# A change to a kernel

A Trainium2 kernel in raw Bass. Each change is traced through the code before it is run; then its result is given, and at the end why.

## The inputs

The reference program's inputs, by name, type and shape:

~~~text
x: float32 [16, 128, 512]
ctx_1024: float32 [16, 128, 256]
fside_BxSx2_0: float32 [16, 128, 2]
L0_xattn_Wq: float32 [512, 512]
L0_xattn_Wkv: float32 [256, 1024]
L0_xattn_Wout: float32 [512, 512]
L0_xattn_bout: float32 [512]
L0_ffn_gate_w: float32 [16, 512]
L0_ffn_bias: float32 [16]
L0_ffn_shared_w1: float32 [352, 512]
L0_ffn_shared_w3: float32 [352, 512]
L0_ffn_shared_w2: float32 [512, 352]
L0_ffn_w1: float32 [16, 352, 512]
L0_ffn_w3: float32 [16, 352, 512]
L0_ffn_w2: float32 [16, 512, 352]
~~~

## The kernel

This version passes the check below. Parts that the changes do not touch are left out, as marked.

~~~python
from contextlib import ExitStack
from math import pi
import concourse.bass as bass
from concourse import mybir
F32 = mybir.dt.float32
F16 = mybir.dt.float16
U32 = mybir.dt.uint32
I32 = mybir.dt.int32
ACT = mybir.ActivationFunctionType
ALU = mybir.AluOpType
AX_X = mybir.AxisListType.X
P = 128
B = 16
DIM, CTX_DIM = 512, 256
KC, KCC = DIM // P, CTX_DIM // P
HEADS, HD = 32, 16
PAIRS = HEADS // 2
STACK = 4 * HD
VW = HD + 1
CH = 4
NCH = HEADS // CH
HALF = HEADS // 2
RING = 4
PLACED = 8
SUB = 2
# ... lines 26 to 28 left out
INNER = 352
W13 = 2 * INNER
ICH = [(0, P), (P, P), (2 * P, INNER - 2 * P)]
T = B * P
GROUPS = B * TOPK
LEAST = (T * TOPK) // (SUB * P)
TILES = LEAST + E - 1
SUBS = SUB * TILES
SHARED = B // SUB
EPS = 1e-5
SCALE = HD ** -0.5
W_SCALE = 2.0 ** 8
ROUND = float(3 << 22)
class TileSems:
    def __init__(self, sem):
        self.xe_loaded = [sem(f"xe_loaded{n}") for n in range(2)]
        self.xe_gathered = [sem(f"xe_gathered{n}") for n in range(2)]
        self.xeT_done = sem("xeT_done")
# ... lines 47 to 55 left out
        self.y_ready = sem("y_ready")
def build(nc, x, ctxT, pos, wq, wkv, wo, bout, gateT, gbias, s13, s2, e13, e2, out):
    with ExitStack() as stack:
        def sb(name, shape, dt=F32):
            return stack.enter_context(nc.sbuf_tensor(name, shape, dt))
# ... lines 61 to 64 left out
        xn2_dram = nc.dram_tensor("xn2_dram", [T, 2 * DIM], F16, kind="Internal").ap()
# ... lines 66 to 70 left out
        parts = used_twice[:, 12 * DIM:16 * DIM].bitcast(F16).rearrange("p (h k) -> p h k", k=STACK)
# ... lines 72 to 78 left out
        before = sb("before", [P, P], F16)
        ones16 = sb("ones16", [P, P], F16)
        carrier_dve, carrier_pool = sb("carrier_dve", [P, 1]), sb("carrier_pool", [P, 2 * SUB + 1])
        minus_half = sb("minus_half", [P, 1])
# ... lines 83 to 101 left out
        prob = sb("prob", [P, RING, CH * P])
        phi = sb("phi", [P, RING, CH * P], F16)
# ... lines 104 to 117 left out
        mask16 = sb("mask16", [P, GROUPS, E], F16)
# ... lines 119 to 130 left out
        token_no = sb("token_no", [P, GROUPS])
        row_no = sb("row_no", [P, P])
        spare_no = sb("spare_no", [P, SUBS])
        gate_hi = sb("gate_hi", [P, GROUPS], F16)
# ... lines 135 to 140 stand in the diff
        gate_lo_at = used_twice[:, 4 * DIM:4 * DIM + GROUPS * SUBS // 2].bitcast(F16).rearrange("p (g t) -> p g t", t=SUBS)
        tile_no = sb("tile_no", [P, SUBS])
        tile_cmp = sb("tile_cmp", [P, TILES, E])
        tile_expert = sb("tile_expert", [P, TILES])
# ... lines 145 to 147 left out
        from_rows = sb("from_rows", [P, SUBS], U32)
        to_rows = sb("to_rows", [P, SUBS], U32)
        w13 = sb("w13", [P, 2, KC, W13])
        w2 = sb("w2", [P, 2, len(ICH), DIM])
        wq_in = w13[:, 0].rearrange("p c n -> p (c n)")[:, 0:KC * DIM].rearrange("p (c n) -> p c n", c=KC)
        wkv_in = w13[:, 1].rearrange("p c n -> p (c n)")[:, 0:KCC * 2 * DIM].rearrange("p (c n) -> p c n", c=KCC)
        wo_in = w2[:].rearrange("p b c n -> p (b c n)")[:, 0:KC * DIM].rearrange("p (c n) -> p c n", c=KC)
        from_at = sb("from_at", [P, 2, SUB], U32)
        to_at = sb("to_at", [P, 2, SUB], U32)
        W2N = len(ICH) * DIM
        each = 2 * (KC * W13 + W2N) // 2
        def split_in(words):
            at = words.bitcast(F16)
            return (at[:, 0:2 * KC * W13].rearrange("p (a c n) -> p a c n", a=2, c=KC),
                    at[:, 2 * KC * W13:].rearrange("p (a c n) -> p a c n", a=2, c=len(ICH)))
        split = {0: split_in(used_twice[:, 0:each]), 1: split_in(used_twice[:, each:2 * each]),
                 "shared": split_in(used_twice_too[:, 0:each])}
        xe = sb("xe", [P, 2, 2, DIM], F16)
        xeT = sb("xeT", [P, 2, 2, KC, P], F16)
# ... lines 167 to 174 stand in the diff
        p_st32 = ps("p_st", [P, 512])
        p_st = p_st32[:].bitcast(F16).rearrange("p (n t) -> p n t", t=P)
        p_sc = [ps(f"p_sc{n}", [P, CH * P]) for n in range(2)]
        p_pv = ps("p_pv", [P, 512])
        pv = p_pv[:, 0:HALF * VW].rearrange("p (h d) -> p h d", d=VW)
        p_xT = p_tr[:].rearrange("p c t -> p (c t)").bitcast(F16).rearrange("p (a c t) -> p a c t", a=2, t=P)
        p_g, p_u, p_hT = p_qk[:, 0:INNER], p_qk[:, DIM:DIM + INNER], p_v[:, 0:len(ICH) * P]
        p_y = p_sc
# ... lines 183 to 200 left out
        shifted = sem("shifted"); exp_ready = sem("exp_ready")
        phi_ready = sem("phi_ready"); plo_ready = sem("plo_ready")
        pv_done = sem("pv_done"); recip_ready = sem("recip_ready"); attn_ready = sem("attn_ready")
# ... lines 204 to 207 left out
        xn2_stored = sem("xn2_stored"); gate_done = sem("gate_done"); logits_kept = sem("logits_kept")
        gate_exp = sem("gate_exp"); route = sem("route"); masks_ready = sem("masks_ready")
        counted = sem("counted"); experts_known = sem("experts_known"); slots_known = sem("slots_known")
        gates_known = sem("gates_known")
        placed = sem("placed"); table_made = sem("table_made"); table_ready = sem("table_ready")
        w13_loaded = [sem(f"w13_loaded{n}") for n in range(2)]
        w2_loaded = [sem(f"w2_loaded{n}") for n in range(2)]
        from_copied = sem("from_copied"); to_copied = sem("to_copied")
        hi13 = sem("hi13"); lo13 = sem("lo13")
        hi2 = sem("hi2"); lo2 = sem("lo2")
        sems = TileSems(sem)
        out_stored = sem("out_stored"); y_added = sem("y_added")
        x_t = x.rearrange("b p d -> p b d")
        block = stack.enter_context(nc.Block())
        def later(b, n):
            return not isinstance(b, int) or b >= n
        def pipeline(body, eng, first, last, loop_from, loops, ahead=()):
            def step(b, par):
                def on(d, part, *args):
                    if isinstance(b, int) and b + d == 0 and part in ahead:
                        return
                    if not isinstance(b, int) or 0 <= b + d < B:
                        part(b + d, (par + d) % 2, *args)
                body(b, on)
            for b in range(first, loop_from):
                step(b, b % 2)
            with eng.Fori(0, loops) as r:
                for u in range(2):
                    step(r * 2 + (loop_from + u), (loop_from + u) % 2)
            for b in range(loop_from + 2 * loops, last + 1):
                step(b, b % 2)
        def tile_count(eng):
            eng.wait_ge(experts_known, 3)
            return eng.value_load(tiles_in_use[0:1, 0:1], min_val=LEAST, max_val=TILES)
        def pairs(body, eng, ahead=None):
            kinds = ["shared"] * SHARED + ["routed"] * TILES + [None] * 2
            def two(r, base):
                for u in range(2):
                    args = r * 2 + (base + u), u, ["routed"] * 3
                    if ahead:
                        ahead(*args)
                    body(*args)
            def one_if_used(j, *args):
                if ahead and args[-1][2]:
                    with eng.If(count > j + (1 - SHARED)):
                        ahead(j, *args)
                body(j, *args)
            def some_if_used(pairs_of):
                first, rest = pairs_of[0], pairs_of[1:]
                with eng.If(count > first[0] - SHARED):
                    one_if_used(*first)
                    if rest:
                        some_if_used(rest)
            for j in range(SHARED + 2):
                if ahead:
                    ahead(j, j % 2, kinds[j:j + 3])
                body(j, j % 2, kinds[j:j + 3])
            with eng.Fori(0, (LEAST - 4) // 2) as r:
                two(r, SHARED + 2)
            count = tile_count(eng)
            done = SHARED + LEAST - 2
# ... lines 269 to 274 stand in the diff
        @block.sync
        def _(sp):
            sp.nop().then_inc(xn2_stored, 16)
# ... lines 278 to 289 left out
            def store_xn2(b, par):
                sp.wait_ge(xn2_lo, b + 1)
                sp.wait_ge(xn2_stored, b * 16 + 16)
                sp.dma_start(xn2_dram[bass.ds(b * P, P)], xn2_parts[:, par].rearrange("p a d -> p (a d)")).then_inc(xn2_stored, 16)
            def load_ctx(b, half):
                if later(b, 2):
                    sp.wait_ge(ctx_lo, b - 1)
                sp.wait_ge(ctx_loaded, b * 16)
                sp.dma_start(ctx_sb[:, half], ctxT[bass.ds(b, 1)].rearrange("o (c p) t -> p (o c) t", p=P)).then_inc(ctx_loaded, 16)
            def step(b, on):
                on(4, load_ctx)
                if isinstance(b, int) and b == B:
                    sp.wait_ge(xn2_stored, 3 * 16)
                    for n in range(2):
                        sp.dma_start(xe[:, n].rearrange("p a d -> p (a d)"), xn2_dram[n * P:(n + 1) * P]).then_inc(sems.xe_loaded[n], 16)
# ... lines 305 to 307 left out
            sp.wait_ge(w_lo, KCC + 2 * KC)
            sp.dma_start(w13[:, 0], s13.rearrange("(c p) n -> p c n", p=P)).then_inc(w_shared, 16)
            sp.dma_start(w2[:, 0, 0:2, :], s2[0:2 * P].rearrange("(c p) n -> p c n", p=P)).then_inc(w_shared, 16)
            sp.dma_start(w2[0:ICH[2][1], 0, 2, :], s2[2 * P:INNER]).then_inc(w_shared, 16)
            pipeline(step, sp, 0, B, 2, (B - 6) // 2)
            sp.wait_ge(xn2_stored, B * 16 + 16)
            def expert_of(j, kept):
# ... lines 315 to 343 stand in the diff
            pairs(pair, sp, ahead=ahead)
            sp.wait_ge(out_stored, (B + 1) * 16)
        @block.tensor
        def _(pe):
            def transpose_rows(rows, done):
                for c in range(KC):
                    mm = pe.transpose(p_tr[:, c, :], rows[:, c * P:(c + 1) * P], ident[:])
                mm.then_inc(done, 1)
            def xn_transpose(b, par):
                pe.wait_ge(ln1_step, b * 4 + 4)
                if later(b, 1):
                    pe.wait_ge(xnT_lo, b)
                if later(b, 3):
# ... lines 357 to 364 left out
            def project_q(b, par, c):
                if c == 0:
# ... lines 367 to 369 left out
                    else:
                        pe.wait_ge(w_lo, KCC + KC)
# ... lines 372 to 394 left out
            def stack_transpose(b, par, g):
                if g == 0:
                    pe.wait_ge(parts_ready, b * 3 + 3)
                    if later(b, 1):
# ... lines 399 to 405 left out
                for n in range(8):
                    h = g % 2 * HEADS + 2 * (8 * (g // 2) + n)
                    mm = pe.transpose(p_st[:, n, :], parts[:, h:h + 2, :].rearrange("p h k -> p (h k)"), ident16[:])
                mm.then_inc(st_done, 1)
            def scores(b, par, c):
# ... lines 411 to 413 left out
                if c == NCH // 2:
                    pe.wait_ge(qT_ready, b * 2 + 2)
                    pe.wait_ge(kT_ready[1], b * 2 + 2)
# ... lines 417 to 423 stand in the diff
                                   kT[:, pair].rearrange("p a t -> p (a t)"), start=True, stop=True)
                mm.then_inc(scored, 1)
            def negmax_transpose(b, par):
                pe.wait_ge(max_ready, b * NCH + NCH)
                pe.wait_ge(kT_ready[1], b * 2 + 2)
                pe.transpose(p_st[:, 0, :], negmax[:], ident16[:]).then_inc(negT_done, 1)
            def shifted_scores(b, par, c):
# ... lines 431 to 437 stand in the diff
                    pe.matmul(to, kT[:, h // 2, h % 2, :], qT[:, h // 2, :], start=True, stop=False)
                    mm = pe.matmul(to, ident16[:, h:h + 1].broadcast_to([P, P]), negmaxT[:], start=False, stop=True)
                mm.then_inc(shifted, 1)
            def weigh_values(b, par, c):
                if c == 0:
                    pe.wait_ge(vlo_ready, b + 1)
                    if later(b, 1):
                        pe.wait_ge(attn_ready, b * 2)
                if c == NCH // 2:
                    pe.wait_ge(attn_ready, b * 2 + 1)
                pe.wait_ge(plo_ready, b * NCH + c + 1)
                for n in range(CH):
                    h = CH * c + n
                    to = pv[:, h % HALF, :]
                    w_hi, w_lo = (t[:, c % RING, n * P:(n + 1) * P] for t in (phi, plo))
# ... lines 453 to 455 left out
                mm.then_inc(pv_done, 1)
# ... lines 457 to 463 left out
            def project_out(b, par, c):
                if c == 0:
                    pe.wait_ge(attnT_lo, b + 1)
                    if not later(b, 1):
                        pe.wait_ge(w_lo, KCC + 2 * KC)
# ... lines 469 to 536 left out
            def rows_transpose(n, u, j, kind):
                if kind == "shared":
                    pe.wait_ge(sems.xe_loaded[u], j * 16 + 16)
                else:
                    pe.wait_ge(sems.xe_gathered[u], (j - (SHARED - 1)) * 16)
# ... lines 542 to 544 left out
                mm.then_inc(sems.xeT_done, 1)
            def gate_up(n, u, j, par, kind):
                pe.wait_ge(sems.xeT_ready, n + 1)
                if kind == "routed":
                    pe.wait_ge(lo13, split_no(j) * KC)
                w = split["shared" if kind == "shared" else par][0]
                for p_out, at, done in ((p_g, 0, sems.g_done), (p_u, INNER, sems.u_done)):
# ... lines 552 to 555 left out
                    mm.then_inc(done, 1)
            def hidden_transpose(n):
                pe.wait_ge(sems.hidden_ready, n + 1)
                for c in range(len(ICH)):
                    mm = pe.transpose(p_hT[:, c * P:(c + 1) * P], hidden[:, c * P:(c + 1) * P], ident[:])
                mm.then_inc(sems.hT_done, 1)
            def down(n, u, j, par, kind):
                pe.wait_ge(sems.hT_hi, n + 1)
                pe.wait_ge(sems.hT_lo, n + 1)
                if later(n, 2):
                    pe.wait_ge(sems.y_ready, n - 1)
                if kind == "routed":
                    pe.wait_ge(lo2, split_no(j) * len(ICH))
# ... lines 569 to 573 left out
                mm.then_inc(sems.y_done, 1)
            def count():
# ... lines 576 to 591 left out
            def pair(j, par, kinds):
                for u in range(SUB):
                    n = j * SUB + u
                    hidden_transpose(n)
                    if u == 0:
                        gate_up(n + 1, 1, j, par, kinds[0])
                    elif kinds[1]:
                        gate_up(n + 1, 0, j + 1, 1 - par, kinds[1])
                    if kinds[1]:
                        rows_transpose(n + 2, u, j + 1, kinds[1])
                    down(n, u, j, par, kinds[0])
                    if kinds[0] == "shared":
                        if n == COUNTED:
                            count()
                        if n == TABLED:
                            place()
# ... lines 608 to 611 left out
            pe.wait_ge(sems.xeT_ready, 1)
            rows_transpose(1, 1, 0, "shared")
            pe.wait_ge(lo13, KC)
            pe.wait_ge(lo2, len(ICH))
# ... lines 616 to 618 left out
        def _(act):
# ... lines 620 to 624 left out
            def q_copy(b, par):
# ... lines 626 to 629 left out
                act.activation(qk[:, 0:DIM], p_qk[:, 0:DIM], ACT.Copy, scale=1 / W_SCALE).then_inc(q_ready, 1)
            def k_copy(b, par):
# ... lines 632 to 635 left out
                act.activation(qk[:, DIM:2 * DIM], p_qk[:, DIM:2 * DIM], ACT.Copy, scale=1 / W_SCALE).then_inc(k_ready, 1)
            def vhi_copy(b, par):
                act.wait_ge(v_done, b + 1)
                if later(b, 2):
                    act.wait_ge(pv_done, b * NCH - NCH)
                act.activation(vhi[:, par, :, 0:HD], p_v[:].rearrange("p (h d) -> p h d", d=HD), ACT.Copy, scale=1 / W_SCALE).then_inc(vhi_ready, 1)
            def hi_copy(b, par):
                act.wait_ge(rot_step, b * 2 + 2)
                if later(b, 1):
                    act.wait_ge(st_done, b * 4)
                act.copy(parts[:, :, 0:HD], rot[:].rearrange("p (h d) -> p h d", d=HD)).then_inc(hi_ready, 1)
            def qT_copy(b, par, half):
                act.wait_ge(st_done, b * 4 + (2 * half + 1))
                if later(b, 1):
                    act.wait_ge(shifted, b * NCH)
# ... lines 651 to 654 left out
                    rows = slice(a * STACK, (a + 1) * STACK)
                    act.copy(kT[rows, 8:16, a, :], p_st[rows]).then_inc(kT_ready[1], 1)
            def exp(b, par, c):
                act.wait_ge(shifted, b * NCH + c + 1)
# ... lines 659 to 664 stand in the diff
                    act.wait_ge(wo_done, b)
                act.copy(attnT[:, 0], p_tr[:]).then_inc(attnT_hi, 1)
            def xn2T_copy(b, par):
                act.wait_ge(xn2T_done, b + 1)
                act.copy(xn2T[:], p_tr[:]).then_inc(xn2T_ready, 1)
            def xn2_high(b, par):
                act.wait_ge(ln2_step, b * 5 + 5)
                if later(b, 1):
                    act.wait_ge(xn2_stored, b * 16)
                act.copy(xn2_parts[:, par, 0], xn2[:, par]).then_inc(xn2_hi, 1)
            def ctx_high(b, par):
                act.wait_ge(ctx_loaded, b * 16 + 16)
                if later(b, 2):
# ... lines 678 to 680 left out
            def weights_high(to, rows, chunks, loaded):
                act.wait_ge(loaded, 16)
                for c in range(chunks):
                    act.activation(to[:, 0, c], rows[:, c], ACT.Copy, scale=W_SCALE).then_inc(w_hi, 1)
            def split_shared():
                act.wait_ge(w_shared, 3 * 16)
                act.wait_ge(shifted, B * NCH)
                for c in range(KC):
                    act.activation(split["shared"][0][:, 0, c], w13[:, 0, c], ACT.Copy, scale=W_SCALE).then_inc(hi13, 1)
                for c, (i, k) in enumerate(ICH):
                    act.activation(split["shared"][1][0:k, 0, c], w2[0:k, 0, c], ACT.Copy, scale=W_SCALE).then_inc(hi2, 1)
            def keep_logits(b, par):
                act.wait_ge(gate_done, b + 1)
                act.copy(logits[:, bass.ds(b, 1), :], p_tr[:, 0:1, 0:E]).then_inc(logits_kept, 1)
# ... lines 695 to 702 left out
            def step(b, on):
# ... lines 704 to 726 left out
                if isinstance(b, int) and b == -2:
                    weights_high(wo16, wo_in, KC, w_o)
            pipeline(step, act, -3, B, 2, (B - 5) // 2, ahead=[ctx_high, xnT_copy])
            act.wait_ge(logits_kept, B)
            act.activation(score[:], logits[:], ACT.Exp, scale=-1.0).then_inc(gate_exp, 1)
            def xeT_copy(n, u):
                act.wait_ge(sems.xeT_done, n + 1)
                if later(n, 2):
                    act.wait_ge(sems.u_done, n - 1)
                act.copy(xeT[:, u], p_xT).then_inc(sems.xeT_ready, 1)
            def gate_act(n):
                act.wait_ge(sems.g_done, n + 1)
                if later(n, 1):
                    act.wait_ge(sems.hidden_ready, n)
                act.activation(act_g[:], p_g, ACT.Silu, scale=1 / W_SCALE).then_inc(sems.act_ready, 1)
            def hT_high(n):
                act.wait_ge(sems.hT_done, n + 1)
                if later(n, 1):
                    act.wait_ge(sems.y_done, n)
                act.copy(hiddenT[:, 0], p_hT.rearrange("p (c t) -> p c t", t=P)).then_inc(sems.hT_hi, 1)
            def w13_high(j, par, c):
# ... lines 748 to 754 stand in the diff
                if c == 0:
                    act.wait_ge(w2_loaded[par], (j - SHARED - par) * 16 + 32)
                    act.wait_ge(sems.y_done, (j - 1) * SUB)
                k = ICH[c][1]
                act.activation(split[par][1][0:k, 0, c], w2[0:k, par, c], ACT.Copy, scale=W_SCALE).then_inc(hi2, 1)
# ... lines 760 to 762 left out
            def pair(j, par, kinds):
                n = j * SUB
                split_next = kinds[1] == "routed"
                hT_high(n)
                if split_next:
                    w13_high(j + 1, 1 - par, 0)
                    w13_high(j + 1, 1 - par, 1)
                gate_act(n + 1)
                if split_next:
                    w13_high(j + 1, 1 - par, 2)
                    w13_high(j + 1, 1 - par, 3)
                if kinds[1]:
                    xeT_copy(n + 2, 0)
                hT_high(n + 1)
                if split_next:
                    w2_high(j + 1, 1 - par, 0)
                    w2_high(j + 1, 1 - par, 1)
                if kinds[1]:
                    gate_act(n + 2)
                if split_next:
                    w2_high(j + 1, 1 - par, 2)
                if kinds[1]:
                    xeT_copy(n + 3, 1)
            pairs(pair, act)
        @block.vector
        def _(dve):
            def ln(step, per, at, b, rows, stats, mv, rstd_ready, rstd, to, part):
                base = b * per + at
                if part == "stats":
                    dve.bn_stats(stats[:], rows).then_inc(step, 1)
                    dve.wait_ge(step, base + 1)
                    dve.memset(carrier_dve[:], 0.0)
                    dve.bn_aggr(mv[:], stats[:]).then_inc(step, 1)
                    dve.wait_ge(step, base + 2)
                    dve.tensor_scalar(mv[:, 1:2], mv[:, 1:2], EPS, None, ALU.add).then_inc(step, 1)
                else:
                    dve.wait_ge(rstd_ready, b + 1)
                    dve.tensor_scalar(to, rows, mv[:, 0:1], rstd[:, 0:1], ALU.subtract, ALU.mult).then_inc(step, 1)
# ... lines 801 to 827 left out
            def weights_low(to, rows, chunks, before_them):
                for c in range(chunks):
                    dve.wait_ge(w_hi, before_them + c + 1)
                    dve.scalar_tensor_tensor(to[:, 1, c], rows[:, c], W_SCALE, to[:, 0, c], ALU.mult, ALU.subtract).then_inc(w_lo, 1)
            def residual(b, par):
                dve.wait_ge(wo_done, b + 1)
                dve.wait_ge(bias_added, b + 1)
                dve.scalar_tensor_tensor(row(b), p_v[:], 1 / W_SCALE, row(b), ALU.mult, ALU.add).then_inc(ln2_step, 1)
            def vlo_make(b, par):
                dve.wait_ge(vhi_ready, b + 1)
                dve.scalar_tensor_tensor(vlo[:, par, :, 0:HD], p_v[:].rearrange("p (h d) -> p h d", d=HD), 1 / W_SCALE,
                                         vhi[:, par, :, 0:HD], ALU.mult, ALU.subtract).then_inc(vlo_ready, 1)
            def rotate_cos(b, par):
# ... lines 841 to 845 left out
                dve.tensor_tensor(rot[:].rearrange("p (h d) -> p h d", d=HD), qk[:].rearrange("p (h d) -> p h d", d=HD), c, ALU.mult).then_inc(rot_step, 1)
            def rotate_add(b, par):
                dve.wait_ge(rot_step, b * 2 + 1)
                dve.wait_ge(swapped, b * 2 + 2)
                dve.tensor_tensor(rot[:], rot[:], swp[:], ALU.add).then_inc(rot_step, 1)
            def parts_double(b, par):
                dve.wait_ge(lo_ready, b + 1)
                q, k = parts[:, 0:HEADS], parts[:, HEADS:2 * HEADS]
# ... lines 854 to 861 left out
            def row_max(b, par, c):
                dve.wait_ge(scored, b * NCH + c + 1)
                if c == 0 and later(b, 1):
                    dve.wait_ge(negT_done, b)
                dve.tensor_reduce(negmax[:, CH * c:CH * c + CH], p_sc[c % 2][:].rearrange("p (h t) -> p h t", t=P),
                                  AX_X, ALU.max, negate=True).then_inc(max_ready, 1)
            def neg_copy(b, par):
                dve.wait_ge(negT_done, b + 1)
# ... lines 870 to 880 stand in the diff
                    dve.wait_ge(attn_ready, b * 2 + 1)
                elif later(b, 1):
                    dve.wait_ge(attnT_done, b)
# ... lines 884 to 886 left out
                dve.tensor_tensor(to, pv[:, :, 0:HD], recip[:].rearrange("p (h o) -> p h o", o=1).broadcast_to([P, HALF, HD]),
                                  ALU.mult).then_inc(attn_ready, 1)
            def w2_low(to, par, c):
                k = ICH[c][1]
                dve.scalar_tensor_tensor(to[1][0:k, 1, c], w2[0:k, par, c], W_SCALE, to[1][0:k, 0, c],
                                         ALU.mult, ALU.subtract).then_inc(lo2, 1)
            def w13_low(to, par, c):
                dve.scalar_tensor_tensor(to[0][:, 1, c], w13[:, par, c], W_SCALE, to[0][:, 0, c],
                                         ALU.mult, ALU.subtract).then_inc(lo13, 1)
            def split_shared():
                dve.wait_ge(w_shared, 3 * 16)
                for c in range(KC):
# ... lines 899 to 916 left out
            for p in range(2):
                for i in range(half):
                    last = dve.tensor_scalar(angle[:, :, p * half + i], pos_sb[:, :, p], 10000.0 ** (-i / half), None, ALU.mult)
            last.then_inc(trig, 1)
            dve.wait_ge(trig, 1)
            dve.tensor_scalar(turns[:], angle[:], 1 / (2 * pi), ROUND, ALU.mult, ALU.add).then_inc(trig, 1)
            dve.wait_ge(trig, 2)
            dve.tensor_scalar(turns[:], turns[:], -ROUND, -2 * pi, ALU.add, ALU.mult).then_inc(trig, 1)
            dve.wait_ge(trig, 3)
            dve.tensor_tensor(turns[:], turns[:], angle[:], ALU.add).then_inc(rot_setup, 1)
# ... lines 927 to 929 left out
            dve.scalar_tensor_tensor(turns[:], angle[:], -1.0, angle[:], ALU.mult, ALU.min).then_inc(rot_setup, 1)
            dve.wait_ge(rot_setup, 3)
            dve.tensor_scalar(turns[:], turns[:], pi / 2, None, ALU.add).then_inc(trig, 1)
# ... lines 933 to 935 left out
            dve.tensor_copy(cos_p[:, :, :, 1], cos_p[:, :, :, 0])
            dve.tensor_scalar(sin_p[:, :, :, 0], sin_p[:, :, :, 1], -1.0, None, ALU.mult).then_inc(tables_ready, 1)
            dve.wait_ge(tables_ready, 1)
# ... lines 939 to 945 stand in the diff
                on(0, row_max, 1)
                on(0, row_max, 2)
                on(-1, normalise, 1)
# ... lines 949 to 952 left out
                on(0, row_max, 7)
                on(0, neg_copy)
                on(-1, attnT_low)
# ... lines 956 to 975 stand in the diff
            def hidden_make(n):
                dve.wait_ge(sems.act_ready, n + 1)
                dve.wait_ge(sems.u_done, n + 1)
                if later(n, 1):
                    dve.wait_ge(sems.hT_done, n)
                dve.tensor_tensor(hidden[:, 0:INNER], p_u, act_g[:], ALU.mult).then_inc(sems.hidden_ready, 1)
# ... lines 982 to 996 stand in the diff
                ins.then_inc(route, 1)
                steps[0] += 1
                dve.wait_ge(route, steps[0])
# ... lines 1000 to 1007 left out
            def routing_scores():
                dve.wait_ge(gate_exp, 1)
                then(dve.tensor_scalar(score[:], score[:], 1.0, None, ALU.add))
                then(dve.reciprocal(score[:], score[:]))
                then(dve.tensor_tensor(routing[:], score[:], each_e(gbias_sb[:], B), ALU.add))
# ... lines 1013 to 1031 left out
            def tiles_make():
# ... lines 1033 to 1042 left out
                dve.tensor_copy(tile_expert_i[:], tile_expert[:]).then_inc(experts_known, 1)
                dve.tensor_tensor(tile_new[:, 2:TILES], tile_expert[:, 2:TILES], tile_expert[:, 0:TILES - 2],
                                  ALU.not_equal).then_inc(experts_known, 1)
                dve.tensor_copy(tiles_in_use[:], tiles_end[:, E - 1:E]).then_inc(experts_known, 1)
# ... lines 1047 to 1067 left out
            def tables():
# ... lines 1069 to 1072 left out
                dve.tensor_copy(to_rows[:], token_at[:]).then_inc(table_ready, 1)
                dve.tensor_scalar(from_rows[:], token_at[:], float(T - 1), None, ALU.min).then_inc(table_ready, 1)
# ... lines 1075 to 1089 left out
            def w13_next(j, par, chunks):
                for c in chunks:
                    dve.wait_ge(hi13, split_no(j) * KC - (KC - 1 - c))
                    w13_low(split[par], par, c)
            def w2_next(j, par, chunks):
                for c in chunks:
                    dve.wait_ge(hi2, split_no(j) * len(ICH) - (len(ICH) - 1 - c))
                    w2_low(split[par], par, c)
            def pair(j, par, kinds):
                for u, split_next, before_hidden, after_hidden in ((0, w13_next, (0, 1), (2, 3)), (1, w2_next, (0, 1), (2,))):
                    n = j * SUB + u
                    hT_low(n)
                    if kinds[1] == "routed":
                        split_next(j + 1, 1 - par, before_hidden)
                    if kinds[0] == "shared":
                        beside(n, 0)
                    if u == 0 or kinds[1]:
                        hidden_make(n + 1)
                    if kinds[1] == "routed":
# ... lines 1109 to 1115 stand in the diff
            def rstd(step, need, to, mv, ready):
                pool.wait_ge(step, need)
                pool.tensor_tensor(to[:], mv[:, 1:2], minus_half[:], ALU.pow).then_inc(ready, 1)
            def rstd1_make(b, par):
# ... lines 1120 to 1126 left out
            pool.memset(minus_half[:], -0.5).then_inc(cleared, 1)
# ... lines 1128 to 1130 left out
            for m in (ident, ident16):
                pool.affine_select(out=m[:], in_=m[:], compare_op=ALU.not_equal, fill=1.0, base=0,
# ... lines 1133 to 1141 left out
            pool.iota(row_no[:], [[1, P]], base=0, channel_multiplier=0, allow_small_or_imprecise_dtypes=True).then_inc(cleared, 1)
            pool.iota(token_no[:], [[P, B], [0, TOPK]], base=-T, channel_multiplier=1, allow_small_or_imprecise_dtypes=True).then_inc(cleared, 1)
            pool.iota(expert_no[:], [[1, E]], base=0, channel_multiplier=0, allow_small_or_imprecise_dtypes=True).then_inc(cleared, 1)
            pool.iota(tile_no[:], [[1, SUBS]], base=0, channel_multiplier=0, allow_small_or_imprecise_dtypes=True).then_inc(cleared, 1)
            pool.iota(spare_no[:], [[0, SUBS]], base=0, channel_multiplier=1, allow_small_or_imprecise_dtypes=True).then_inc(cleared, 1)
# ... lines 1147 to 1153 left out
            def bias_add(b, par):
                pool.wait_ge(ln1_step, b * 4 + 4)
                pool.tensor_tensor(row(b), row(b), bout_sb[:], ALU.add).then_inc(bias_added, 1)
            def rotate_swapped(b, par):
# ... lines 1158 to 1164 left out
                for side in range(2):
                    pool.tensor_tensor(s3[:, :, :, side], q3[:, :, :, 1 - side],
                                       t3[:, :, :, side].broadcast_to([P, 2 * HEADS, ROT]), ALU.mult).then_inc(swapped, 1)
# ... lines 1168 to 1171 left out
            def plo_make(b, par, c):
                pool.wait_ge(phi_ready, b * NCH + c + 1)
                if later(b, 1) or c >= RING:
                    pool.wait_ge(pv_done, b * NCH + c + 1 - RING)
                pool.tensor_tensor(plo[:, c % RING, :], prob[:, c % RING, :], phi[:, c % RING, :], ALU.subtract).then_inc(plo_ready, 1)
            pool.wait_ge(tables_ready, 1)
            def xn2_low(b, par):
                pool.wait_ge(xn2_hi, b + 1)
                pool.tensor_tensor(xn2_parts[:, par, 1], xn2[:, par], xn2_parts[:, par, 0], ALU.subtract).then_inc(xn2_lo, 1)
            pool.wait_ge(w_bout, 16)
            def step(b, on):
# ... lines 1183 to 1192 left out
                on(4, ctx_low)
                on(3, rotate_swapped)
                on(4, rstd1_make)
                on(2, plo_make, 0)
                on(2, plo_make, 1)
            pipeline(step, pool, -4, B, 1, (B - 5) // 2, ahead=[rstd1_make, ctx_low])
            def gather(j, par):
                q = (j - SHARED) * SUB
                pool.tensor_copy(from_at[:, par], from_rows[:, bass.ds(q, SUB)]).then_inc(from_copied, 1)
                pool.wait_ge(from_copied, j - (SHARED - 1))
                for u in range(SUB):
                    pool.wait_ge(sems.xeT_done, j * SUB + (u - 1))
                    pool.tensor_tensor(carrier_pool[:, u:u + 1], minus_half[:], minus_half[:], ALU.mult)
                    pool.indirect_dma_start(out=xe[:, u].rearrange("p a d -> p (a d)"), out_offset=None, in_=xn2_dram,
                                            in_offset=bass.IndirectOffsetOnAxis(ap=from_at[:, par, u:u + 1], axis=0)).then_inc(sems.xe_gathered[u], 16)
            def ahead(j, par, kinds):
                if kinds[0] == "routed" and kinds[2]:
                    gather(j + 2, par)
            def add_rows(j, par):
                q = (j - SHARED) * SUB
                pool.tensor_copy(to_at[:, par], to_rows[:, bass.ds(q, SUB)]).then_inc(to_copied, 1)
# ... lines 1214 to 1226 stand in the diff
                        pool.wait_ge(table_ready, 2)
                        pool.wait_ge(xn2_stored, B * 16 + 16)
                        gather(SHARED, 0)
                    if j == SHARED - 1:
                        gather(SHARED + 1, 1)
# ... lines 1232 to 1238 stand in the diff
    from concourse.bass_utils import run_bass_kernel_spmd
    def turned(a):
        return np.ascontiguousarray(np.swapaxes(np.asarray(a), -1, -2))
    w = {k[len("L0_"):]: np.asarray(v) for k, v in inputs.items() if k.startswith("L0_")}
    arrays = {
# ... lines 1244 to 1248 left out
        "s13": turned(np.concatenate([w["ffn_shared_w1"], w["ffn_shared_w3"]], axis=0)),
        "s2": turned(w["ffn_shared_w2"]),
        "e13": turned(np.concatenate([w["ffn_w1"], w["ffn_w3"]], axis=1)),
        "e2": turned(w["ffn_w2"]),
# ... lines 1253 to 1255 left out
    args = {k: nc.dram_tensor(k, v.shape, mybir.dt.from_np(v.dtype), kind="ExternalInput").ap() for k, v in arrays.items()}
    out = nc.dram_tensor("out", (T + P, DIM), F32, kind="ExternalOutput").ap()
# ... lines 1258 to 1260 left out
~~~

## The check

Each version is built for the chip and then run in the instruction-level simulator with its race detector on. The run must end, and the outputs must be finite and agree with the reference within bounds. A version can fail by a data race, a semaphore race, a deadlock, NaN or inf, wrong values, a read of memory that it has not written, or a refusal by the build. The simulator fills memory that was never written with NaN and refuses most reads of bytes that still belong to an earlier tile. The race detector takes semaphore waits and drains, with what follows from them, as order. Queue order serves between TensorE's matmuls and transposes, except in the row-tile case below; on another engine it does not order a compute instruction's write after an earlier compute instruction's read, whatever the distance. It also counts as data races, when nothing orders them, two engines on one PSUM bank and 32-partition quadrant, reads included; two matmuls from different row tiles of one tiling mode into one bank and quadrant; and two Pool instructions in which different Q7 cores both read or both write the same 16 partitions, the cores being counted from each operand's start partition. A wait on an engine's compute instruction covers its earlier compute instructions. Most reads of SBUF or PSUM bytes last written under another tensor's name are refused, padding included.

## Change 1, to the kernel above

~~~diff
--- before.py
+++ after.py
@@ -135,6 +135,7 @@
         gate_lo = sb("gate_lo", [P, GROUPS], F16)
         gate_at = sb("gate_at", [P, SUBS])
         token_at = sb("token_at", [P, SUBS])
+        ye = prob[:].rearrange("p r n -> p (r n)").rearrange("p (b u d) -> p b u d", b=2, d=DIM)
         row_is = prob[:].rearrange("p r n -> p (r n)").bitcast(F16).rearrange("p (g t) -> p g t", t=P)
         in_sub = phi[:].rearrange("p r n -> p (r n)")[:, 0:GROUPS * SUBS].rearrange("p (g t) -> p g t", t=SUBS)
         number_at = used_twice[:, 0:GROUPS * SUBS].bitcast(F16).rearrange("p (g k t) -> p g k t", k=2, t=SUBS)
@@ -167,8 +168,7 @@
         act_g = sb("act_g", [P, INNER])
         hidden = sb("hidden", [P, len(ICH) * P])
         hiddenT = sb("hiddenT", [P, 2, len(ICH), P], F16)
-        ye = sb("ye", [P, 2, DIM])
-        xn2_parts = ye[:].rearrange("p b d -> p (b d)").bitcast(F16).rearrange("p (b a d) -> p b a d", a=2, d=DIM)
+        xn2_parts = sb("xn2_parts", [P, 2, 2, DIM], F16)
         p_tr = ps("p_tr", [P, KC, P])
         p_qk = ps("p_qk", [P, 2 * DIM])
         p_v = ps("p_v", [P, DIM])
@@ -269,6 +269,7 @@
             with eng.Fori(0, (TILES - 1 - LEAST) // 2) as r:
                 some_if_used([(r * 2 + (done + u), u, ["routed"] * 3) for u in range(2)])
             some_if_used([(j, j % 2, kinds[j:j + 3]) for j in range(SHARED + TILES - 3, SHARED + TILES)])
+            return count
         def split_no(j):
             return j - (SHARED - 2)
         assert SHARED % 2 == 0 and LEAST % 2 == 0 and TILES % 2 == 1
@@ -315,29 +316,44 @@
                 e = sp.value_load(tile_expert_i[0:1, bass.ds(j - SHARED, 1)], min_val=0, max_val=E - 1)
                 new = {"cond": sp.value_load(tile_new[0:1, bass.ds(j - SHARED, 1)], min_val=0, max_val=1)} if kept else {}
                 return e, new
-            def load_weights(j, par, kept):
-                e, new = expert_of(j, kept)
-                done = split_no(j - 2) if kept else 1
+            def load_weights(j, par):
+                e, new = expert_of(j, True)
+                done = split_no(j - 2)
                 sp.wait_ge(lo13, done * KC)
                 sp.dma_start(w13[:, par], e13[bass.ds(e, 1)].rearrange("o (c p) n -> p (o c) n", p=P), **new).then_inc(w13_loaded[par], 16)
                 sp.wait_ge(lo2, done * len(ICH))
                 sp.dma_start(w2[:, par, 0:2, :], e2[bass.ds(e, 1), 0:2 * P].rearrange("o (c p) n -> p (o c) n", p=P), **new).then_inc(w2_loaded[par], 16)
                 sp.dma_start(w2[0:ICH[2][1], par, 2, :], e2[bass.ds(e, 1), 2 * P:INNER].rearrange("o p n -> (o p) n"), **new).then_inc(w2_loaded[par], 16)
+            FIRST = SHARED // 2
+            def first_weights(n):
+                for par in range(2):
+                    piece = n - (FIRST + par) * SUB
+                    if piece not in range(3):
+                        continue
+                    if piece == 0:
+                        sp.wait_ge(experts_known, 3)
+                    e, _ = expert_of(SHARED + par, False)
+                    if piece < 2:
+                        sp.wait_ge(lo13, KC)
+                        c = piece * KC // 2
+                        sp.dma_start(w13[:, par, c:c + KC // 2], e13[bass.ds(e, 1), c * P:(c + KC // 2) * P].rearrange("o (c p) n -> p (o c) n", p=P)).then_inc(w13_loaded[par], 16)
+                    else:
+                        sp.wait_ge(lo2, len(ICH))
+                        sp.dma_start(w2[:, par, 0:2, :], e2[bass.ds(e, 1), 0:2 * P].rearrange("o (c p) n -> p (o c) n", p=P)).then_inc(w2_loaded[par], 16)
+                        sp.dma_start(w2[0:ICH[2][1], par, 2, :], e2[bass.ds(e, 1), 2 * P:INNER].rearrange("o p n -> (o p) n")).then_inc(w2_loaded[par], 16)
             def load_rows(n, u):
                 sp.wait_ge(sems.xeT_done, n - 1)
                 sp.dma_start(xe[:, u].rearrange("p a d -> p (a d)"), xn2_dram[n * P:(n + 1) * P]).then_inc(sems.xe_loaded[u], 16)
             def ahead(j, par, kinds):
                 if kinds[0] == "routed" and kinds[2]:
-                    load_weights(j + 2, par, True)
+                    load_weights(j + 2, par)
             def pair(j, par, kinds):
                 if kinds[0] == "shared":
-                    if j in (SHARED // 2, SHARED // 2 + 1):
-                        sp.wait_ge(experts_known, 3)
-                        load_weights(j + SHARED // 2, par, False)
                     for u in range(SUB):
                         n = j * SUB + u
                         if kinds[1] == "shared":
                             load_rows(n + 2, u)
+                        first_weights(n)
                         sp.wait_ge(sems.y_ready, n + 1)
                         sp.dma_start(out[n * P:(n + 1) * P], stream[:, n, :]).then_inc(out_stored, 16)
             sp.dma_start(out[T:T + P], stream[:, 0, :]).then_inc(out_stored, 16)
@@ -417,7 +433,7 @@
                 if c >= 2:
                     pe.wait_ge(max_ready, b * NCH + c - 1)
                 elif later(b, 1):
-                    pe.wait_ge(exp_ready, b * NCH - 1 + c)
+                    pe.wait_ge(phi_ready, b * NCH - 1 + c)
                 for n in range(2):
                     pair = 2 * c + n
                     mm = pe.matmul(p_sc[c % 2][:, 2 * n * P:(2 * n + 2) * P], qT[:, pair, :],
@@ -431,7 +447,7 @@
                 if c == 0:
                     pe.wait_ge(negT_ready, b + 1)
                 if c >= 2:
-                    pe.wait_ge(exp_ready, b * NCH + c - 1)
+                    pe.wait_ge(phi_ready, b * NCH + c - 1)
                 for n in range(CH):
                     h = CH * c + n
                     to = p_sc[c % 2][:, n * P:(n + 1) * P]
@@ -659,6 +675,9 @@
                 if later(b, 1) or c >= RING:
                     act.wait_ge(plo_ready, b * NCH + c + 1 - RING)
                 act.activation(prob[:, c % RING, :], p_sc[c % 2][:], ACT.Exp, scale=SCALE).then_inc(exp_ready, 1)
+                if later(b, 1) or c >= RING:
+                    act.wait_ge(pv_done, b * NCH + c + 1 - RING)
+                act.activation(phi[:, c % RING, :], p_sc[c % 2][:], ACT.Exp, scale=SCALE).then_inc(phi_ready, 1)
             def attnT_copy(b, par):
                 act.wait_ge(attnT_done, b + 1)
                 if later(b, 1):
@@ -748,7 +767,7 @@
                 if c == 0:
                     if isinstance(j, int) and j == SHARED:
                         act.wait_ge(table_made, 1)
-                    act.wait_ge(w13_loaded[par], (j - SHARED - par) * 8 + 16)
+                    act.wait_ge(w13_loaded[par], (j - SHARED - par) * 8 + 32)
                     act.wait_ge(sems.u_done, (j - 1) * SUB)
                 act.activation(split[par][0][:, 0, c], w13[:, par, c], ACT.Copy, scale=W_SCALE).then_inc(hi13, 1)
             def w2_high(j, par, c):
@@ -870,11 +889,6 @@
                 if later(b, 1):
                     dve.wait_ge(shifted, b * NCH)
                 dve.tensor_copy(negmaxT[:], p_st[:, 0, :]).then_inc(negT_ready, 1)
-            def phi_make(b, par, c):
-                dve.wait_ge(exp_ready, b * NCH + c + 1)
-                if later(b, 1) or c >= RING:
-                    dve.wait_ge(pv_done, b * NCH + c + 1 - RING)
-                dve.tensor_copy(phi[:, c % RING, :], prob[:, c % RING, :]).then_inc(phi_ready, 1)
             def normalise(b, par, half):
                 dve.wait_ge(pv_done, b * NCH + (half + 1) * (NCH // 2))
                 if half:
@@ -939,7 +953,6 @@
             def step(b, on):
                 on(0, kT_copy)
                 on(-1, normalise, 0)
-                on(-1, phi_make, 7)
                 on(0, vlo_make)
                 on(0, row_max, 0)
                 on(1, xnT_low)
@@ -956,20 +969,13 @@
                 if isinstance(b, int) and b == B - 0:
                     split_shared()
                 on(1, rotate_cos)
-                on(0, phi_make, 0)
                 on(1, rotate_add)
-                on(0, phi_make, 1)
-                on(0, phi_make, 2)
                 on(2, ln1_norm)
                 on(-1, residual)
                 on(3, ln1_stats)
                 on(-1, ln2_stats)
                 on(1, parts_double)
-                on(0, phi_make, 3)
-                on(0, phi_make, 4)
                 on(-1, ln2_norm)
-                on(0, phi_make, 5)
-                on(0, phi_make, 6)
                 if isinstance(b, int) and b == -2:
                     weights_low(wo16, wo_in, KC, KCC + KC)
             pipeline(step, dve, -3, B, 3, (B - 6) // 2, ahead=[ln1_stats, ln1_norm, xnT_low])
@@ -982,15 +988,15 @@
             def hT_low(n):
                 dve.wait_ge(sems.hT_hi, n + 1)
                 dve.tensor_tensor(hiddenT[:, 1], p_hT.rearrange("p (c t) -> p c t", t=P), hiddenT[:, 0], ALU.subtract).then_inc(sems.hT_lo, 1)
-            def y_take(n, u, kind):
+            def y_take(n, u, j, par, kind):
                 dve.wait_ge(sems.y_done, n + 1)
                 if kind == "shared":
                     dve.scalar_tensor_tensor(row(n), p_y[u][:], W_SCALE ** -2, row(n), ALU.mult, ALU.add).then_inc(sems.y_ready, 1)
                 else:
                     q = n - B
-                    if later(n, B + SUB):
-                        dve.wait_ge(y_added, q * 16 - u * 16)
-                    dve.tensor_scalar(ye[:, u], p_y[u][:], gate_at[:, bass.ds(q, 1)], None, ALU.mult).then_inc(sems.y_ready, 1)
+                    if later(j, SHARED + 2):
+                        dve.wait_ge(y_added, (j - (SHARED + 1)) * (SUB * 16))
+                    dve.tensor_scalar(ye[:, par, u], p_y[u][:], gate_at[:, bass.ds(q, 1)], None, ALU.mult).then_inc(sems.y_ready, 1)
             hidden_make(0)
             steps = [0]
             def then(ins):
@@ -1109,7 +1115,7 @@
                         split_next(j + 1, 1 - par, after_hidden)
                     if kinds[0] == "shared":
                         beside(n, 1)
-                    y_take(n, u, kinds[0])
+                    y_take(n, u, j, par, kinds[0])
             pairs(pair, dve)
         @block.gpsimd
         def _(pool):
@@ -1214,13 +1220,11 @@
                 pool.wait_ge(to_copied, j - (SHARED - 1))
                 for u in range(SUB):
                     pool.wait_ge(sems.y_ready, j * SUB + (u + 1))
-                    if u or later(j, SHARED + 1):
-                        pool.wait_ge(y_added, q * 16 + u * 16)
+                    if u == 0 and later(j, SHARED + 1):
+                        pool.wait_ge(y_added, q * 16)
                     pool.tensor_tensor(carrier_pool[:, SUB + u:SUB + u + 1], minus_half[:], minus_half[:], ALU.mult)
                     pool.indirect_dma_start(out=out, out_offset=bass.IndirectOffsetOnAxis(ap=to_at[:, par, u:u + 1], axis=0),
-                                            in_=ye[:, u], in_offset=None, compute_op=ALU.add).then_inc(y_added, 16)
-                pool.wait_ge(y_added, q * 16 + SUB * 16)
-                pool.tensor_tensor(carrier_pool[:, 2 * SUB:2 * SUB + 1], minus_half[:], minus_half[:], ALU.mult)
+                                            in_=ye[:, par, u], in_offset=None, compute_op=ALU.add).then_inc(y_added, 16)
             def pair(j, par, kinds):
                 if kinds[0] == "shared":
                     if j == SHARED - 2:
@@ -1232,7 +1236,9 @@
                         pool.wait_ge(out_stored, (B + 1) * 16)
                 else:
                     add_rows(j, par)
-            pairs(pair, pool, ahead=ahead)
+            used = pairs(pair, pool, ahead=ahead)
+            pool.wait_ge(y_added, used * (SUB * 16))
+            pool.tensor_tensor(carrier_pool[:, 2 * SUB:2 * SUB + 1], minus_half[:], minus_half[:], ALU.mult)
 def kernel(**inputs):
     import numpy as np
     import concourse.bacc as bacc
~~~

### Trace

1. Hunks in order.
 - `ye` becomes a view of `prob` beside `row_is`, shaped two pair-buffers by `u` by 512 words.
 - `xn2_parts` gets its own SBUF tensor; the old `ye` tensor goes.
 - `pairs` returns `count`.
 - SP: `first_weights` loads the first two routed experts' weights in pieces spread over shared steps; `w13_loaded` gets 32 instead of 16 per first load.
 - PE: `scores` and `shifted_scores` wait on `phi_ready` instead of `exp_ready`.
 - ACT: `exp` also writes `phi` from `p_sc`, after a `pv_done` wait; the `w13_high` wait grows by 16.
 - DVE: `phi_make` and its eight calls go; `y_take` uses `ye[:, par, u]` and a new `y_added` wait.
 - Pool: `add_rows` waits on `y_added` only at `u == 0`; the wait after the two adds moves to the kernel's end with `used`.

2. Space and shape of `ye`. `prob` holds 4*512 = 2048 fp32 words per partition; `(b u d)` is 2*2*512 = 2048. `xn2_parts` is 2*2*512*2 = 4096 bytes, and the dropped `ye` was 2*512*4 = 4096. Net growth is zero.

3. Who else touches `prob`? The ACT `exp` writes, the Pool `plo_make` reads, and `row_is`, used in building the routing tables by `place()` on PE at `n == TABLED` inside the shared pairs. The first `ye` write is at n = 16 after `dve.wait_ge(sems.y_done, n + 1)`, a PE increment behind `place()` in program order. Each `plo_make` precedes its PE use through `plo_ready`. The name is still `prob`, and each `ye` slot is written before its scatter reads it.

4. Does `phi` have the right bytes and order? The same Exp on the same `p_sc` gives fp16 `phi`, and `plo = prob - phi` stays correct. `plo_make` waits `phi_ready`, and that ACT instruction follows the `prob` write on the same engine, so both are covered. Slot c%4 of `phi` is rewritten after `pv_done` b*8+c-3 and `plo_ready` of the same number, covering PE and Pool readers. For b = 0, c = 4 the value is 1, chunk 0. An ACT write of fp16 to SBUF is legal.

5. Is `p_sc` reused before ACT's second read? `shifted_scores` at c waits `phi_ready` b*8+c-1, meaning chunk c-2 is finished, the same bank. `scores` at b = 1, c = 0 waits 7 (chunk 6, bank 0); c = 1 waits 8 (chunk 7). The moved increment covers the second read.

6. Can ACT's new `pv_done` wait form a cycle? `exp(b,7)` needs `pv_done` b*8+4, and PE's `scores(b+1,1)` needs `phi_ready` b*8+8. PE therefore has to issue `weigh_values(b,3)` before `scores(b+1,1)`. Likewise `shifted_scores(b,7)` needs chunk 5, hence `weigh_values(b,1)`. The PE and ACT step orders are left out, so the printed lines show no cycle and cannot fully exclude one.

7. What did `phi_make` carry on DVE? Its waits were `exp_ready` and `pv_done`. `rotate_add` has its own `rot_step` wait, `parts_double` its `lo_ready`, `residual` its `wo_done`, and `normalise` its `pv_done`. The reuse of `vlo` by parity is covered by `vhi_ready`, since `vhi_copy` waits `pv_done`. Some guards are in left-out lines.

8. `first_weights`. FIRST = 4: parity 0 takes n = 8, 9, 10; parity 1 takes n = 10, 11, 12. `w13` pieces are chunks 0:2 and 2:4, 16 each, so 32. `w13_high` waits at j = 8 and j = 9 for 32, and at j = 10 for 16+32 = 48, matching one more load. The third load waits for `lo13` of `split_no(8)` = 2, so 8, which follows the 32 wait. Two transfers sharing the semaphore are harmless as only the total is awaited. `experts_known` is awaited at n = 8 and n = 10 before any index load. This closes.

9. `ye` reuse. `y_take` at j = 10 waits `y_added` (10-9)*32 = 32. Pool issues nothing for j = 9 before `y_added` reaches q*16 = 32, so 32 means both adds of j = 8. At j = 11 the value is 64. Final: `used * 32` equals the two adds of each used tile. `to_at[:, par]` is rewritten at j after Pool's wait at j-1 for (j-9)*32, which covers pair j-2. All close.

10. The two adds of one pair. Before, the condition `if u or later(j, SHARED + 1)` with value `q * 16 + u * 16` made the u = 1 scatter wait for the u = 0 scatter. Now `if u == 0 and later(...)` leaves u = 1 with only `y_ready` and the carrier instruction. At j = 8, u = 0 issues an accumulate into `out`, and u = 1 issues another after `y_ready` 18. `y_ready` comes from DVE and says nothing about the first transfer landing. Both are in flight on one queue; the Trainium skill's DMA page says two DMAs through one engine are not ordered and that an accumulate must wait for the earlier DMA's semaphore.

11. Can the rows be disjoint? Real tokens of one expert are distinct across the two subtiles. Unfilled slots go to spare rows: `spare_no` is `[[0, SUBS]]` with `channel_multiplier=1`, the same value p in every subtile, and `out` has only T + P rows, so 128 spares. `from_rows` clamps with `float(T - 1)`, so spare entries lie at T or above. A last tile of an expert with fewer than 128 rows has more than 128 spare slots in 256, which must repeat a row between u = 0 and u = 1. A detector that takes the whole `out` operand sees the overlap at j = 8 at once; one that follows actual rows sees it at the first sparsely filled tile. The added values there may well be zero, so outputs need not change, yet the accesses stay unordered.

12. Ranking. The unordered pair of read-modify-write scatters on `out` is present on every schedule. The step 6 cycle is only possible in unseen order and comes second. The doubt left is whether the detector compares two accumulating scatters from one queue at all. The forecast is a data race on `out`.

Verdict before the run: it fails with a data race (chance of passing: 36 in 100).

### Result

The version failed with a data race.

~~~text
RaceCondition: Single-core race (core 0)
READ(out) without proper synchronization with prior op WRITE(out) that updates y_added to 80, but this READ only waited on y_added >= 64. Both are SDMA packets (numbered per (queue, engine) ring, over the whole run, in the order their producers registered them): prior is packet #16 on SWDGE queue 0 (qPoolDynamic) engine 0; current is packet #17 on SWDGE queue 0 (qPoolDynamic) engine 0: same ring (engine 0), but no packet from #16 up to (not including) #17 carries DMB, and a bit on the later packet itself orders nothing before it. Remedy: DMB on the earlier packet (or one between them) if the p [cut]
Prior Instruction I-8381 :  PL DMACopy out=[dt.float32@out_set:[[512, 2176], [1, 512]]] in=[dt.float32@prob_set:[[2048, 128], [1, 512]], dt.uint32@to_at_set:[[4, 128], [1, 1]], R[Pool_last_index_8379]] queue=qPoolDynamic mode=Copy oob_is_err=True cce_op=AluOpType.add single_packet=False ant_dge_precooked=False  update:S[y_added]+=16
Current Instruction I-8388 :  PL DMACopy out=[dt.float32@out_set:[[512, 2176], [1, 512]]] in=[dt.float32@prob_set+512:[[2048, 128], [1, 512]], dt.uint32@to_at_set+1:[[4, 128], [1, 1]], R[Pool_last_index_8386]] queue=qPoolDynamic mode=Copy oob_is_err=True cce_op=AluOpType.add single_packet=False ant_dge_precooked=False  update:S[y_added]+=16
~~~

## Trying a fix

Step 10 found this fault. Count 80 is the prior add, pair 10 at u = 0 (q = 4); the current add, u = 1 on `prob_set+512`, has only that pair's wait for 64. Restoring `q * 16 + u * 16` for u = 1 orders it; the message's remedy is cut.

~~~diff
--- before.py
+++ after.py
@@ -1221,6 +1221,6 @@
                 for u in range(SUB):
                     pool.wait_ge(sems.y_ready, j * SUB + (u + 1))
-                    if u == 0 and later(j, SHARED + 1):
-                        pool.wait_ge(y_added, q * 16)
+                    if u or later(j, SHARED + 1):
+                        pool.wait_ge(y_added, q * 16 + u * 16)
                     pool.tensor_tensor(carrier_pool[:, SUB + u:SUB + u + 1], minus_half[:], minus_half[:], ALU.mult)
                     pool.indirect_dma_start(out=out, out_offset=bass.IndirectOffsetOnAxis(ap=to_at[:, par, u:u + 1], axis=0),
~~~

At pair 10 the second add now waits for 80, and at pair 8 for 16, so each add follows all earlier ones. The wait needs only increments already issued, so it adds no cycle. The pair buffers of `ye`, the wait in `y_take` and the final `used * (SUB * 16)` keep their counts. The remaining risk is a second fault in the later register loops or at the final wait, hidden until now; that risk looks small. Chance of passing: 86 in 100.

The patched version passed the check.

The run confirms that the restored wait is enough for the check; the patched version was not run on a chip. It cures the fault: the u = 1 add now awaits the u = 0 add's full count. Given up is the overlap of the two adds of one pair. The pair buffers of `ye` and the single closing wait with `used` stay.

## Why change 1 failed

The deciding rule is in the message (same ring, no DMB) and in the Trainium skill's DMA page: an accumulate must await the semaphore of an earlier DMA that touches the same bytes. Before the change, `q * 16 + u * 16` supplied that wait inside a pair, and the wait for `q * 16 + SUB * 16` closed each pair.

On a chip an addition to a repeated row can be lost. Whether a row that matters repeats inside one pair rests on left-out table lines; likely only spare rows past T do. Chip not run.

The trace in hindsight. The forecast was right, by the right cause. Step 10 decided it.

Step 9 is false in "Pool issues nothing for j = 9 before `y_added` reaches q*16 = 32": the `to_at` copy comes before that wait, and `gather(11)` before `add_rows`. The scatters are held back, so its counts of 32 and 64 stand.

Step 11 left open where the race shows. The first report is j = 10, not j = 8, so row-level tracking is likely; its repeated spare rows and zero values remain guesses on left-out lines.

Steps 3, 6 and 7 rested partly on left-out lines. The patched version leaves the waits of step 6 as they were and completes, so the possible cycle does not arise in the checked run.

To carry over. When a change drops or narrows a semaphore wait between indirect accumulating DMAs into one tensor, check that each one awaits the full count of every earlier one that may touch the same rows. A shared queue does not order the later one's read or write after the earlier one's write.
